# A change to a kernel

A Trainium2 kernel in raw Bass. Each change is traced through the code before it is run; then its result is given, and at the end why.

## The inputs

The reference program's inputs, by name, type and shape:

~~~text
x: float32 [16, 256, 1024]
ctx_2048: float32 [16, 256, 1024]
L0_attn_w_q: float32 [1024, 1024]
L0_attn_w_k: float32 [1024, 1024]
L0_attn_w_v: float32 [1024, 1024]
L0_attn_w_o: float32 [1024, 1024]
L0_ffn_A: float32 [8, 64, 1024]
L0_ffn_B: float32 [8, 1024, 64]
L0_ffn_Wr: float32 [8, 1024]
L0_ffn_br: float32 [8]
~~~

## The kernel

This version passes the check below. Parts that the changes do not touch are left out, as marked.

~~~python
from contextlib import ExitStack
import numpy as np
import concourse.bass as bass
from concourse import mybir
F32 = mybir.dt.float32
F16 = mybir.dt.float16
BF16 = mybir.dt.bfloat16
ALU = mybir.AluOpType
ACT = mybir.ActivationFunctionType
AX = mybir.AxisListType
P = 128
NB = 16
T = 256
NT = T // P
D = 1024
DT = D // P
H = 16
HD = D // H
NPAIR = H // 2
GROUP = 128
NG = D // GROUP
BANK = 512
NJ = 3
PVW = HD + 2
E = 8
R = 64
ER = E * R
ERT = ER // P
MASK = -1e30
NO_SCORE = 3e38
W_SCALE = 256.0
# ... lines 32 to 45 left out
def split_product(pe, out, lhs, rhs, n_tiles, part=None):
    for a in part or range(n_tiles):
        for k, (i, j) in enumerate(((0, 1), (1, 0), (0, 0))):
            last = pe.matmul(out, lhs(i, a), rhs(j, a), start=a == 0 and k == 0,
                             stop=a == n_tiles - 1 and k == 2)
    return last
# ... lines 52 to 79 left out
def program(nc, x, ctx, w_q, w_k, w_v, w_o, A, B, Wr, br, rope_cos, rope_sin, out):
    scratch = nc.dram_tensor("after_self_attention", (NB, T, D), F32, kind="Internal").ap()
    queries = nc.dram_tensor("queries", (NB, NT, P, 2 * D), F16, kind="Internal").ap()
    with ExitStack() as st:
        def sb(name, shape, dt=F32):
            return st.enter_context(nc.sbuf_tensor(name, shape, dt))
        ident = sb("ident", [P, P])
        mask = sb("mask", [P, 2 * P])
        ps_j = [st.enter_context(nc.psum_tensor(f"ps_j{k}", [P, BANK], F32)) for k in range(NJ)]
        ps_s = [st.enter_context(nc.psum_tensor(f"ps_s{k}", [P, BANK], F32)) for k in range(2)]
        ps_t = [st.enter_context(nc.psum_tensor(f"ps_t{k}", [P, BANK], F32)) for k in range(2)]
        ps_o = st.enter_context(nc.psum_tensor("ps_o", [P, BANK], F32))
# ... lines 92 to 109 stand in the diff
    ident, mask = consts
    ps_j, ps_s, ps_t, ps_ob = banks
# ... lines 112 to 132 stand in the diff
    prob = sb("prob", [P, 2, 3 * P])
    halves = sb("halves", [P, 2, 2, 3 * P], F16)
    probT = sb("probT", [P, 2, 2, 3, P], F16)
# ... lines 136 to 148 left out
    def staging(name, slots, pairs):
        with ExitStack() as tmp:
            return [tmp.enter_context(nc.sbuf_tensor(f"{n}_{name}", shape, dt)) for n, shape, dt in
# ... lines 152 to 154 left out
    woT = sb("wT3", [P, 2, DT, D], F16)
    last_set = staging("o", 2, 1)
# ... lines 157 to 162 stand in the diff
    q_t = queries.rearrange("b n p d -> (b n) p d")
    GP = NB * NPAIR
    SCORES, SUMS = 1, 2
    extra = {0: ("v", 0, 0), 1: ("v", 0, 2)}
    for b in range(NB):
# ... lines 168 to 172 left out
        if b > 0:
            extra[g + 4], extra[g + 5] = ("o", b - 1, 0), ("o", b - 1, 1)
        if b + 1 < NB:
# ... lines 176 to 184 stand in the diff
    for g in range(4):
# ... lines 186 to 188 left out
    NQKV = 3 * DT
    def tiles_at(g, k):
        return [number[c] for c in made[g][k:k + 1]] if g in made else []
    def staged(n):
        if n < NQKV:
            stage, below, sign, rows = first_set
            return stage[:, n % NS], below[:], sign[:, n % 2], rows[:, n % 2]
        stage, below, sign, rows = last_set
        return stage[:, n % 2], below[:], sign[:, 0], rows[:, 0]
# ... lines 198 to 201 left out
    order = []
# ... lines 203 to 206 left out
    place = {c: n for n, c in enumerate(order)}
    values = [c for c in order if c[0] == "v"]
    step_of = {c: g for g, c in extra.items()}
    NM = NT * NB
    x_load, q_load, q_store, stats_at, apply_at, split_at = {}, {}, {}, {}, {}, {}
    for m in range(2, NM):
        g, second = NPAIR * (m // 2 - 1), m % 2
        x_load[max(g + 3 if second else g - 2, -1)] = m
# ... lines 215 to 226 stand in the diff
    split = {c: n for n, c in enumerate(splits)}
    def in_xin(c):
        return c[1] != 1 if c[0] == "x" else c[1] in (NM - 3, NM - 1)
# ... lines 230 to 234 left out
    def bank(c):
        return ps_j[place[c] % NBANK]
    def ready(c):
        return place[c] + 1
    with st:
        def sem(name):
            return st.enter_context(nc.semaphore(name))
# ... lines 242 to 248 left out
        compared = sem("compared")
# ... lines 250 to 262 stand in the diff
        q2T_in = sem("q2T_in")
        res_in = [sem(f"res_in{k}") for k in range(2)]
        x1_out = [sem(f"x1_out{k}") for k in range(2)]
        q_out = sem("q_out")
        swapped = [sem(f"swapped{p}") for p in range(2)]
        j_ready = sem("j_ready")
# ... lines 269 to 283 left out
        v_hi = sem("v_hi")
# ... lines 285 to 289 left out
        yT_in = sem("yT_in")
# ... lines 291 to 293 left out
        zeroed = sem("zeroed")
        block = st.enter_context(nc.Block())
        def freed(c):
            if c[0] == "qk":
                return raw_done, c[1] + 1
            k = place[c] % NBANK
            return j_free[k], len([o for o in order[k:place[c] + 1:NBANK] if o[0] != "qk"])
# ... lines 301 to 307 left out
        def sum_stored(m):
            return x1_out[m % 2], 16 * (m // 2 + 1)
        def weights_loaded(n):
            if n < NQKV:
# ... lines 312 to 320 stand in the diff
                return [aT[:, i, 4 * j:4 * j + 4, bass.ts(k, P)] for i in range(2)]
            if c < 2 * ERT + DT:
                return [bT[:, i, :, bass.ts(c - 2 * ERT, P)] for i in range(2)]
# ... lines 324 to 326 left out
        def bank_of(c):
            to = halves_of(c)[0]
            n = to.shape[1] * to.shape[2]
            return bank(("w", 0, c))[:, 0:n].rearrange("p (a n) -> p a n", a=to.shape[1])
        def factor(c):
# ... lines 332 to 350 stand in the diff
                m, t = tiles[n]
                if NS <= n < NQKV:
# ... lines 353 to 357 left out
            def transpose_weights(n):
                m, t = tiles[n]
# ... lines 360 to 373 stand in the diff
            def transpose_tile(c):
# ... lines 375 to 377 left out
                if c[0] == "q":
                    if m > 0:
                        sp.wait_ge(q_out, 16 * m)
                    to = q2T[:]
                else:
                    if b > 1:
                        sp.wait_ge(j_ready, ready(("qk", NPAIR * (b - 1) - 1, 0)))
# ... lines 385 to 390 left out
            def load_sum(m):
                sp.wait_ge(x_lo, split[before(("q", m))] + 1)
                sp.dma_start(tile(("q", m)), x_t[m]).then_inc(sum_loaded(m)[0], 16)
            def store_sum(m):
                for j in (0, 1):
                    sp.wait_ge(*freed(("o", m // 2, 2 * (m % 2) + j)))
                sp.dma_start(scr_t[m], tile(("q", m))).then_inc(sum_stored(m)[0], 16)
            def transpose_y(b):
                sp.wait_ge(y_lo, NPAIR * b + NPAIR)
# ... lines 400 to 410 stand in the diff
                if g > 0:
# ... lines 412 to 428 left out
            for to, source in ((cos, rope_cos), (sin, rope_sin)):
                sp.dma_start(to[:], source).then_inc(tables_in, 16)
# ... lines 431 to 438 left out
            for g in range(GEND):
                if g in q_load:
                    load_sum(q_load[g])
                if g in x_load:
# ... lines 443 to 449 stand in the diff
                if g in q_store:
# ... lines 451 to 458 stand in the diff
                    transpose_weights(n)
                if 0 <= g - SCORES < GP:
                    transpose_probabilities(g - SCORES)
# ... lines 462 to 468 stand in the diff
        def _(pe):
            def claim(c):
                if place[c] >= NBANK:
                    pe.wait_ge(*freed(order[place[c] - NBANK]))
                return bank(c)
            def queries_and_keys(g):
                b, s = g // NPAIR, g % NPAIR
                to = claim(("qk", g, 0))
                if s == 0:
                    pe.wait_ge(*x_transposed(2 * b + 1))
                if b == 0:
                    for m in range(2):
                        pe.wait_ge(*weights_transposed(number[m, s]))
# ... lines 482 to 491 left out
            def weighted_sums(g):
# ... lines 493 to 502 left out
                last.then_inc(o_ready, 1)
            def product_of_values(c):
                b, j = c[1], c[2]
                to = claim(c)
                pe.wait_ge(*x_transposed(2 * b + j // 2))
                if b == 0 and j < 2:
                    for t in range(4):
                        pe.wait_ge(*weights_transposed(number[2, 4 * j + t]))
                split_product(pe, to[:], lambda i, a: xT[:, b % 2, i, a, bass.ts(j // 2, P)],
                              lambda i, a: wvT[:, i, a, bass.ts(j % 2, BANK)], DT) \
                    .then_inc(j_ready, 1)
            def out_projection(c):
                b, j = c[1], c[2]
# ... lines 516 to 522 stand in the diff
            def expert_transposes(c):
                to = claim(("w", 0, c))
                if c < 2 * ERT:
# ... lines 526 to 528 left out
                    for a in range(4):
                        last = pe.transpose(to[:, bass.ts(a, P)],
                                            a_in[:, k, bass.ts(4 * j + a, P)], ident[:])
                elif c < 2 * ERT + DT:
                    if c == 2 * ERT:
                        pe.wait_ge(b_loaded, 16 * DT)
# ... lines 535 to 567 left out
        def _(act):
            def scaled_rows(n):
                sign, rows = staged(n)[2:]
                act.wait_ge(signs, n + 1)
# ... lines 572 to 580 stand in the diff
                                              scale=scale[:, n % NS, g:g + 1])
                    last.then_inc(halved, 1)
            def high_ahead(c):
# ... lines 584 to 589 stand in the diff
                    act.wait_ge(*transposed(splits[split[c] - 1]))
                act.activation(xh[:, 0], tile(c), ACT.Copy).then_inc(x_hi, 1)
            def high_values(c):
                b, j = c[1], c[2]
                act.wait_ge(j_ready, ready(c))
                if b > 0:
                    act.wait_ge(o_ready, NPAIR * (b - 1) + 4 * (j % 2) + 4)
                act.activation(v[:, 0, j // 2, bass.ts(j % 2, H // 2), 0:HD],
                               bank(c)[:].rearrange("p (h d) -> p h d", d=HD),
                               ACT.Copy, scale=1.0 / W_SCALE).then_inc(v_hi, 1)
# ... lines 600 to 624 left out
            for g in range(GEND):
# ... lines 626 to 633 left out
                if 0 <= g - SCORES < GP:
                    probabilities(g - SCORES)
                for n in tiles_at(g, 1):
# ... lines 637 to 642 stand in the diff
                    scaled_rows(n)
        @block.gpsimd
        def _(pool):
# ... lines 646 to 651 stand in the diff
            def sines(g):
# ... lines 653 to 656 left out
            def low_y(g):
                pair = bass.ts(g % NPAIR, P)
                pool.wait_ge(y_hi, g + 1)
                pool.tensor_tensor(yh[:, :, 1, pair], y[:, g % 2], yh[:, :, 0, pair],
                                   ALU.subtract).then_inc(y_lo, 1)
# ... lines 662 to 671 left out
            pool.wait_ge(zeroed, 3)
# ... lines 673 to 677 left out
            for g in range(GEND):
# ... lines 679 to 682 left out
                if g in stats_at:
                    reciprocal_root(stats_at[g])
                if 0 <= g - SCORES < GP:
# ... lines 686 to 691 stand in the diff
                stage, below, sign, _ = staged(n)
# ... lines 693 to 698 left out
                if n >= NS:
                    dve.wait_ge(halved, 2 * (n - NS) + 2)
# ... lines 701 to 754 left out
            def add_projection(c):
                m = 2 * c[1] + c[2] // 2
                z = tile(("q", m))[:, bass.ts(c[2] % 2, BANK)]
                dve.wait_ge(j_ready, ready(c))
                dve.wait_ge(*sum_loaded(m))
                dve.scalar_tensor_tensor(z, bank(c)[:], 1.0 / W_SCALE, z, ALU.mult, ALU.add) \
                    .then_inc(freed(c)[0], 1)
# ... lines 762 to 803 left out
            for g in range(GEND):
# ... lines 805 to 822 left out
                if 0 <= g - SUMS < GP:
                    normalised(g - SUMS)
                for c in experts.get(g, []) if g == GP + 2 else []:
# ... lines 826 to 832 stand in the diff
    NBANK = len(ps_j)
    ps_o = ps_ob[:, 0:2 * NT * PVW].rearrange("p (e n d) -> p e n d", e=2, n=NT)
    ps_l = ps_ob[:, 2 * NT * PVW:2 * NT * PVW + NT * E].rearrange("p (n e) -> p n e", n=NT)
    st = ExitStack()
    def sb(name, shape, dt=F32):
        return st.enter_context(nc.sbuf_tensor(name, shape, dt))
    def sem(name):
        return st.enter_context(nc.semaphore(name))
    x_t = scratch.rearrange("b (n p) d -> b p n d", p=P)
    q_t = queries.rearrange("b n p d -> b p n d")
    ctx_t = ctx.rearrange("b (n p) d -> b p n d", p=P)
    out_t = out.rearrange("b (n p) d -> b p n d", p=P)
    GP = NB * NPAIR
    SUMS = 3
    FIRST, SECOND = range(DT // 2), range(DT // 2, DT)
# ... lines 848 to 855 left out
    GEND = NPAIR * (NB + 2)
# ... lines 857 to 859 left out
    LAST = ((("h", 0, 2),),
# ... lines 861 to 863 left out
            (("k", 2, -1), ("k", 3, -1), ("t", 1, 2), ("e", 0, 2)),
# ... lines 865 to 893 stand in the diff
        negmax = sb("negmax2", [P, 2, 2, NT])
        rinv = sb("rinv2", [P, 2, NT])
        stats_x2 = sb("stats_x2", [P, NT, 2, 6])
# ... lines 897 to 906 left out
        rank = sb("rank", [P, NT, E])
        best = sb("best", [P, NT])
        total = sb("total", [P, NT])
# ... lines 910 to 916 stand in the diff
        q_norm = sem("q_norm")
# ... lines 918 to 920 left out
        out_done = [sem(f"out_done{k}") for k in range(3)]
        j_ready = sem("j_ready2")
        j_free = [sem(f"j_free2_{k}") for k in range(NBANK)]
        hi_done = sem("hi_done2")
        v_hi = sem("v_hi2")
        v_done = sem("v_done2")
# ... lines 927 to 933 left out
        recip_done = sem("recip_done2")
        y_done = sem("y_done2")
# ... lines 936 to 944 left out
        zeroed = sem("zeroed2")
        block = st.enter_context(nc.Block())
# ... lines 947 to 953 stand in the diff
            return len([o for o in order[:place[c] + 1] if o[0] in "kxt"])
# ... lines 955 to 957 left out
        def _(sp):
# ... lines 959 to 965 left out
                    .then_inc(transposed(g)[0], 16)
# ... lines 967 to 988 stand in the diff
                    sp.dma_start(qT[(b + 1) % 2][:], q_t[b + 1]).then_inc(qT_in[(b + 1) % 2], 16)
# ... lines 990 to 995 stand in the diff
                transpose_probabilities(g)
            for f in range(NB - 3, NB):
                store(f)
            for k in range(3):
                sp.wait_ge(out_done[k], 16 * len(range(k, NB, 3)))
        @block.tensor
        def _(pe):
            def claim(c):
                if place[c] >= NBANK:
                    pe.wait_ge(*freed(order[place[c] - NBANK]))
                return bank(c)
# ... lines 1007 to 1013 left out
            def scores(g):
                b, t = g // NPAIR, g % NPAIR
                slot = b % 2
                if t == 0 and b > 0:
                    pe.wait_ge(*freed(("k", b, 3)))
# ... lines 1019 to 1024 left out
                causal_scores(pe, ps_s,
                              lambda i, r, n: qT[slot][r, n, bass.ts(DT * i + t, P)],
# ... lines 1027 to 1034 stand in the diff
                for e in range(2):
                    last = weights_times_values(pe, ps_o[:, e],
                                                lambda i, k: probT[:, g % 2, e, i, k],
                                                v[:, b % 2], 2 * t + e)
                last.then_inc(o_ready, 1)
            def logits(f):
                pe.wait_ge(*freed(("x", f, 3)))
                pe.wait_ge(y_done, min(NPAIR * (f + 2) - 1 - SUMS, GP))
                for n in range(NT):
                    last = split_product(pe, ps_l[:, n],
                                         lambda i, a: x3T[:, i, a, bass.ts(n, P)],
                                         lambda i, a: rT[:, i, a, :], DT)
                last.then_inc(l_ready, 1)
            def hidden(f, n, part):
# ... lines 1049 to 1051 left out
                if part is SECOND:
                    last.then_inc(j_ready, 1)
            def hidden_transposes(f, n):
                to = claim(("t", f, n))
                pe.wait_ge(*freed(("h", f, n)))
                for a in range(ERT):
                    last = pe.transpose(to[:, bass.ts(a, P)], hg[:, n, bass.ts(a, P)], ident[:])
                last.then_inc(j_ready, 1)
            def expert_out(f, j):
                n, half = j // 2, j % 2
                to = claim(("e", f, j))
                pe.wait_ge(*freed(("t", f, n)))
# ... lines 1064 to 1070 stand in the diff
                if g % NPAIR == NPAIR - 1 and 0 <= g // NPAIR - 1 < NB:
# ... lines 1072 to 1077 stand in the diff
                        transposes(kv, ("k", b, k))
                    elif kind == "x":
# ... lines 1080 to 1088 left out
        def _(act):
            def high(dst, c):
                act.wait_ge(j_ready, ready(c))
                act.activation(dst, bank(c)[:], ACT.Copy).then_inc(hi_done, 1)
            def pair(k):
                return slice(2 * k, 2 * k + 2)
            def high_of(c):
                kind, b, k = c
                if kind == "t":
                    return hT[:, 0, k]
# ... lines 1099 to 1106 stand in the diff
                               kv[:, n].rearrange("p (h d) -> p h d", d=HD),
                               ACT.Copy).then_inc(v_hi, 1)
            def norm_apply(f, a):
# ... lines 1110 to 1116 stand in the diff
                act.wait_ge(gating, 7 * f + 2)
# ... lines 1118 to 1128 left out
            def high_last_queries(n):
                act.wait_ge(q_norm, n + 1)
                act.activation(qh_last[:, n, 0], q_last[:, n], ACT.Copy).then_inc(q_hi, 1)
            for g in range(GEND):
# ... lines 1133 to 1137 left out
                if g < GP:
# ... lines 1139 to 1146 stand in the diff
                    values(r, 1)
# ... lines 1148 to 1154 left out
        def _(pool):
            def reciprocal_root(n):
                pool.wait_ge(ln_stat, 8 * n + 8)
                pool.tensor_tensor(rstd[:], rstd[:], minus_half[:], ALU.pow) \
                    .then_inc(ln_pow, 1)
                pool.wait_ge(ln_pow, 2 * n + 1)
# ... lines 1161 to 1167 stand in the diff
                    .then_inc(v_done, 1)
            def residual(g):
                b, t = g // NPAIR, g % NPAIR
                if t == 0:
# ... lines 1172 to 1178 stand in the diff
                    pool.wait_ge(prob_hi, 2 * g + e + 1)
                    pool.tensor_tensor(halves[:, g % 2, e, 1, :], prob[:, g % 2, e],
# ... lines 1181 to 1192 stand in the diff
                    .then_inc(q_pow, 1)
            def low_last_queries(n):
                pool.wait_ge(q_hi, n + 1)
                pool.tensor_tensor(qh_last[:, n, 1], q_last[:, n], qh_last[:, n, 0],
                                   ALU.subtract).then_inc(q_lo, 1)
            for g in range(GEND):
# ... lines 1199 to 1203 left out
                if 0 <= g - SUMS < GP:
# ... lines 1205 to 1212 stand in the diff
                    values(r + 1, 0)
                if s == 0 and 1 <= r < NB:
                    values(r, 1)
        @block.vector
# ... lines 1217 to 1223 stand in the diff
                    dve.wait_ge(ln_done, 2 * n)
                dve.wait_ge(ln_stat, 8 * n + 4)
                dve.memset(nothing[:], 0.0)
                for a in range(NT):
                    dve.bn_aggr(mv[:, a, :], stats_x2[:, a]).then_inc(ln_stat, 1)
# ... lines 1229 to 1233 left out
            def low(dst, hi, c):
                dve.wait_ge(hi_done, halves_done(c))
                src = bank(c)[:].rearrange("p (a n) -> p a n", a=hi.shape[1])
                dve.tensor_tensor(dst, src, hi, ALU.subtract).then_inc(freed(c)[0], 1)
            def low_pair(to, c):
                a = slice(2 * c[2], 2 * c[2] + 2)
# ... lines 1240 to 1246 stand in the diff
            def biased_logits(f):
                dve.wait_ge(l_ready, f + 1)
                if NPAIR * (f + 2) - 1 - SUMS < GP:
                    dve.wait_ge(o_ready, NPAIR * (f + 2) - SUMS)
                dve.scalar_tensor_tensor(
                    logit[:], ps_l, 1.0 / E_SCALE,
                    bias[:].unsqueeze(1).broadcast_to([P, NT, E]),
                    ALU.mult, ALU.add).then_inc(l_read, 1)
# ... lines 1255 to 1277 left out
            def gated(f, n):
# ... lines 1279 to 1282 left out
                dve.tensor_tensor(hg[:, n].rearrange("p (e r) -> p e r", e=E),
                                  bank(c)[:].rearrange("p (e r) -> p e r", e=E),
                                  gate[:, n].unsqueeze(2).broadcast_to([P, E, R]),
                                  ALU.mult).then_inc(freed(c)[0], 1)
# ... lines 1287 to 1293 left out
            def normalised(g):
                b, t = g // NPAIR, g % NPAIR
                dve.wait_ge(o_ready, g + 1)
                dve.reciprocal(rinv[:], ps_o[:, :, :, HD]).then_inc(recip_done, 1)
                if t == 0 and b > 2:
# ... lines 1299 to 1305 stand in the diff
            def last_stats():
                dve.wait_ge(x1_in, 16 * NB)
                for n in range(NT):
                    for j in range(2):
                        dve.bn_stats(q_stats[:, n, j, :],
                                     x1[:, (NB - 1) % 2, n, bass.ts(j, BANK)]).then_inc(q_stat, 1)
# ... lines 1312 to 1316 left out
                dve.tensor_scalar(q_rstd[:], q_mv[:, :, 1], LN_EPS, float(HD), ALU.add,
                                  ALU.mult).then_inc(q_stat, 1)
            def last_queries(n):
# ... lines 1320 to 1326 stand in the diff
                    maxima(g)
                if r == NB - 2 and s >= NPAIR - NT:
                    last_queries(s - (NPAIR - NT))
                if s == 7 and 0 <= r - 1 < NB:
# ... lines 1331 to 1336 stand in the diff
                    elif kind == "x":
                        low_pair(x3T, ("x", b, k))
# ... lines 1339 to 1380 left out
~~~

## The check

Each version is built for the chip and then run in the instruction-level simulator with its race detector on. The run must end, and the outputs must be finite and agree with the reference within bounds. A version can fail by a data race, a semaphore race, a deadlock, NaN or inf, wrong values, a read of memory that it has not written, or a refusal by the build. The simulator fills memory that was never written with NaN and refuses most reads of bytes that still belong to an earlier tile. The race detector takes semaphore waits and drains, with what follows from them, as order. Queue order serves between TensorE's matmuls and transposes, except in the row-tile case below; on another engine it does not order a compute instruction's write after an earlier compute instruction's read, whatever the distance. It also counts as data races, when nothing orders them, two engines on one PSUM bank and 32-partition quadrant, reads included; two matmuls from different row tiles of one tiling mode into one bank and quadrant; and two Pool instructions in which different Q7 cores both read or both write the same 16 partitions, the cores being counted from each operand's start partition. A wait on an engine's compute instruction covers its earlier compute instructions. Most reads of SBUF or PSUM bytes last written under another tensor's name are refused, padding included.

## Change 1, to the kernel above

~~~diff
--- before.py
+++ after.py
@@ -92,18 +92,23 @@
         banks = (ps_j, ps_s, ps_t, ps_o)
         consts = (ident, mask)
         with ExitStack() as tmp:
-            begun = second_half_inputs(nc, tmp, "ahead")
-        self_attention(nc, consts, banks, (w_q, w_k, w_v, w_o), rope_cos, rope_sin, x, scratch,
-                       queries, A, B, Wr, br, ctx, begun)
-        second_half(nc, consts, banks, scratch, queries, ctx, begun, out)
-def second_half_inputs(nc, st, name):
+            begun = second_half_inputs(nc, tmp, "ahead",
+                                       (("a_in", [P, ERT, D]), ("b_in", [P, DT, ER]),
+                                        ("r_in", [E, D])))
+        yT_last = st.enter_context(nc.semaphore("yT_last"))
+        left = self_attention(nc, consts, banks, (w_q, w_k, w_v, w_o), rope_cos, rope_sin, x,
+                              scratch, queries, A, B, Wr, br, ctx, begun, yT_last)
+        second_half(nc, consts, banks, scratch, queries, ctx, begun, left, yT_last, out)
+def second_half_inputs(nc, st, name, between):
     def sb(what, shape, dt=F32):
         return st.enter_context(nc.sbuf_tensor(f"{what}_{name}", shape, dt))
-    return (sb("aT", [P, 2, DT, ER], F16), sb("bT", [P, 2, ERT, D], F16), sb("kv", [P, NT, D]),
+    kept = [sb("aT", [P, 2, DT, ER], F16), sb("bT", [P, 2, ERT, D], F16), sb("kv", [P, NT, D]),
             sb("rT", [P, 2, DT, E], F16), sb("bias", [P, E]), sb("rank_of", [P, E]),
-            sb("kT", [P, 2, 2, DT, T], F16), sb("qT0", [P, NT, 2 * D], F16))
+            sb("kT", [P, 2, 2, DT, T], F16), sb("qT0", [P, NT, 2 * D], F16)]
+    inner = [sb(*b) for b in between]
+    return kept + [sb("v2", [P, 2, 2, NT, H, HD + 1], F16)] + inner
 def self_attention(nc, consts, banks, mats, rope_cos, rope_sin, x, scratch, queries, A, B, Wr, br,
-                   ctx, begun):
+                   ctx, begun, yT_last):
     st = ExitStack()
     def sb(name, shape, dt=F32):
         return st.enter_context(nc.sbuf_tensor(name, shape, dt))
@@ -112,21 +117,15 @@
     ps_j = ps_j + ps_t
     ps_o = ps_ob[:, 0:2 * NT * PVW].rearrange("p (e n d) -> p e n d", e=2, n=NT)
     NBANK = len(ps_j)
-    with ExitStack() as tmp:
-        second_half_inputs(nc, tmp, "place")
-        a_in = tmp.enter_context(nc.sbuf_tensor("a_in", [P, ERT, D], F32))
-        b_in = tmp.enter_context(nc.sbuf_tensor("b_in", [P, DT, ER], F32))
-        r_in = tmp.enter_context(nc.sbuf_tensor("r_in", [E, D], F32))
-    aT, bT, kv, rT, bias, rank_of, kT, qT0 = begun
+    aT, bT, kv, rT, bias, rank_of, kT, qT0, v2, a_in, b_in, r_in = begun
     wqT, wkT, wvT = [sb(f"wT{m}", [P, 2, DT, D], F16) for m in range(3)]
     xT = sb("xT", [P, 2, 2, DT, T], F16)
-    xin = sb("xin", [P, D])
+    v = sb("v", [P, 2, NT, H, HD + 1], F16)
     cos = sb("cos", [P, T])
     sin = sb("sin", [P, T])
     xh = sb("xh", [P, 2, D], F16)
     y = sb("y", [P, 2, NT, P])
     yh = sb("yh", [P, NT, 2, D], F16)
-    v = sb("v", [P, 2, NT, H, HD + 1], F16)
     raw = sb("raw", [P, 2, 2, T])
     swp = sb("swp", [P, 2, T])
     qk = sb("qk", [P, 2, 2, T], F16)
@@ -157,6 +156,7 @@
     yT = sb("yT", [P, 2, DT, T], F16)
     q2T = sb("q2T", [P, 2 * DT, P], F16)
     xres = sb("xres", [P, 2, BANK])
+    xin = sb("xin", [P, D])
     wT = (wqT, wkT, wvT, woT)
     x_t = x.rearrange("b (n p) d -> (b n) p d", p=P)
     scr_t = scratch.rearrange("b (n p) d -> (b n) p d", p=P)
@@ -176,9 +176,7 @@
             extra[g + 6], extra[g + 7] = ("v", b + 1, 0), ("v", b + 1, 2)
         else:
             extra[g + 6], extra[g + 7] = ("o", b - 1, 2), ("o", b - 1, 3)
-    for j in range(4):
-        extra[GP + 3 + j] = ("o", NB - 1, j)
-    GEND = GP + 12
+    GEND = GP + 4
     made = {-1: [(2, 0), (2, 1), (2, 2), (2, 3), (0, 0), (1, 0), (0, 1), (1, 1)]}
     for g in range(NPAIR - 2):
         made[g] = [(0, g + 2), (1, g + 2)] + ([(2, 4 + g)] if g < 4 else [])
@@ -215,12 +213,12 @@
         stats_at[g + 4 if second else g - 1] = ("x", m)
         apply_at[g + 5 if second else g] = ("x", m)
         split_at[g + 5 if second else g + 2] = ("x", m)
-    for m in range(NM):
+    for m in range(NM - NT):
         g = step_of["o", m // 2, 2 * (m % 2) + 1]
-        q_load[g - 2 if m >= NM - 3 else g - 1] = m
+        q_load[g - 2 if m == NM - 3 else g - 1] = m
         q_store[g + 1] = m
-        if m < NM - NT:
-            stats_at[g + 1], apply_at[g + 2], split_at[g + 2] = ("q", m), ("q", m), ("q", m)
+        stats_at[g + 1], apply_at[g + 2], split_at[g + 2] = ("q", m), ("q", m), ("q", m)
+    q_load[GP], q_load[GP + 2] = NM - 2, NM - 1
     norms = [("x", 0), ("x", 1)] + [stats_at[g] for g in sorted(stats_at)]
     splits = [("x", 0), ("x", 1)] + [split_at[g] for g in sorted(split_at)]
     norm = {c: n for n, c in enumerate(norms)}
@@ -250,13 +248,14 @@
         signs = sem("signs")
         halved = sem("halved")
         wT_in = [sem(f"wT_in{p}") for p in range(2)]
-        woT_in = sem("woT_in")
+        woT_in = [sem(f"woT_in{i}") for i in range(2)]
         a_loaded = [sem(f"a_loaded{k}") for k in range(ERT)]
         b_loaded = sem("b_loaded")
         r_loaded = sem("r_loaded")
         kv_in = sem("kv_in")
         begun_in = sem("begun_in")
         ahead_hi = sem("ahead_hi")
+        first_hi = sem("first_hi")
         x_first = [sem(f"x_first{k}") for k in range(2)]
         x_in = sem("x_in")
         xT_in = [sem(f"xT_in{k}") for k in range(2)]
@@ -312,9 +311,9 @@
                 return w_in[n % NS], 16 * (n // NS + 1)
             return wo_in[n % 2], 16 * ((n - NQKV) // 2 + 1)
         def weights_transposed(n):
-            if n < NQKV:
-                return wT_in[n % 2], 16 * (n // 2 + 1)
-            return woT_in, 16 * (n - NQKV + 1)
+            return wT_in[n % 2], 16 * (n // 2 + 1)
+        def half_transposed(n, i):
+            return woT_in[i], 16 * (n - NQKV + 1)
         def halves_of(c):
             if c < 2 * ERT:
                 k, j = c // 2, c % 2
@@ -332,19 +331,19 @@
             return E_SCALE if c < NX else 1.0
         @block.sync
         def _(sp):
-            def load_experts():
+            def load_experts(a, b):
                 sp.wait_ge(j_ready, ready(("v", NB - 1, 3)))
                 rows = A.rearrange("e r d -> (e r) d")
-                for k in range(ERT):
+                for k in a:
                     sp.dma_start(a_in[:, k], rows[k * P:k * P + P]).then_inc(a_loaded[k], 16)
-                for k in range(DT):
+                for k in b:
                     sp.dma_start(b_in[:, k].rearrange("p (e r) -> p e r", e=E),
                                  B[:, k * P:k * P + P, :].rearrange("e p r -> p e r")) \
                         .then_inc(b_loaded, 16)
-                sp.dma_start(r_in[:], Wr).then_inc(r_loaded, 16)
             def load_first():
                 sp.wait_ge(j_ready, ready(("qk", GP - 1, 0)))
                 sp.dma_start(kv[:], ctx[0].rearrange("(n p) d -> p n d", p=P)).then_inc(kv_in, 16)
+                sp.dma_start(r_in[:], Wr).then_inc(r_loaded, 16)
                 sp.dma_start(qT0[:], queries[0].rearrange("n p d -> p n d")).then_inc(begun_in, 16)
                 sp.dma_start(bias[:], br.partition_broadcast(P)).then_inc(begun_in, 16)
             def load_weights(n):
@@ -360,14 +359,20 @@
                 if n == NQKV:
                     for k in (1, 2):
                         sp.wait_ge(*weights_transposed(NQKV - k))
-                sp.wait_ge(halved, 2 * n + 2)
-                sp.dma_start_transpose(
-                    wT[m][:, :, :, bass.ts(t, P)].rearrange("p i a o -> p (i a) o"),
-                    staged(n)[3].rearrange("p i d -> p (i d)")) \
-                    .then_inc(weights_transposed(n)[0], 16)
                 after = n + NS if n < NQKV else n + 2
                 if n < NQKV - NS or NQKV <= n < 4 * DT - 2:
                     load_weights(after)
+                to = wT[m][:, :, :, bass.ts(t, P)]
+                if n < NQKV:
+                    sp.wait_ge(halved, 2 * n + 2)
+                    sp.dma_start_transpose(to.rearrange("p i a o -> p (i a) o"),
+                                           staged(n)[3].rearrange("p i d -> p (i d)")) \
+                        .then_inc(weights_transposed(n)[0], 16)
+                else:
+                    for i in range(2):
+                        sp.wait_ge(halved, 2 * n + i + 1)
+                        sp.dma_start_transpose(to[:, i], staged(n)[3][:, i]) \
+                            .then_inc(half_transposed(n, i)[0], 16)
             def load_x(m):
                 sp.wait_ge(x_lo, split[before(("x", m))] + 1)
                 sp.dma_start(xin[:], x_t[m]).then_inc(x_in, 16)
@@ -400,11 +405,13 @@
                 if b > 0:
                     sp.wait_ge(j_ready, ready(("o", b - 1, 3)))
                 else:
-                    sp.wait_ge(*weights_transposed(4 * DT - 1))
+                    for i in range(2):
+                        sp.wait_ge(*half_transposed(4 * DT - 1, i))
                 for n in range(NT):
                     sp.dma_start_transpose(
                         yT[:, :, :, bass.ts(n, P)].rearrange("p i a q -> p (i a) q"),
-                        yh[:, n].rearrange("p i d -> p (i d)")).then_inc(yT_in, 16)
+                        yh[:, n].rearrange("p i d -> p (i d)")) \
+                        .then_inc(yT_in if b < NB - 1 else yT_last, 16)
             def swap(g):
                 p = g % 2
                 sp.wait_ge(raw_done, g + 1)
@@ -443,7 +450,7 @@
                     load_x(x_load[g])
                 if g - 1 in split_at:
                     transpose_tile(split_at[g - 1])
-                if g % NPAIR == 2 and NPAIR < g < GEND - NPAIR:
+                if g % NPAIR == 2 and g > NPAIR:
                     transpose_y(g // NPAIR - 1)
                 if g - 2 in split_at and split_at[g - 2][0] == "q":
                     store_queries(split_at[g - 2][1])
@@ -451,8 +458,9 @@
                     store_sum(q_store[g])
                 if g < GP:
                     swap(g)
-                if g == GP - 4:
-                    load_experts()
+                if GP - 4 <= g < GP:
+                    load_experts(*((range(2), ()), (range(2, ERT), ()), ((), range(4)),
+                                   ((), range(4, DT)))[g - GP + 4])
                 if g == GP:
                     load_first()
                 for n in tiles_at(g, 0):
@@ -462,7 +470,8 @@
                 for n in tiles_at(g, 1) + tiles_at(g, 2):
                     transpose_weights(n)
             for k in range(2):
-                sp.wait_ge(x1_out[k], 16 * NB)
+                sp.wait_ge(x1_out[k], 16 * (NB - 1))
+                sp.wait_ge(res_in[k], 16 * NB)
             sp.wait_ge(q_out, 16 * (NM - NT))
             sp.wait_ge(begun_in, 32)
         @block.tensor
@@ -516,7 +525,8 @@
                 to = claim(c)
                 pe.wait_ge(yT_in, 32 * (b + 1))
                 if b == 0 and j == 0:
-                    pe.wait_ge(*weights_transposed(4 * DT - 1))
+                    for i in range(2):
+                        pe.wait_ge(*half_transposed(4 * DT - 1, i))
                 split_product(pe, to[:], lambda i, a: yT[:, i, a, bass.ts(j // 2, P)],
                               lambda i, a: woT[:, i, a, bass.ts(j % 2, BANK)], DT) \
                     .then_inc(j_ready, 1)
@@ -572,9 +582,9 @@
                 act.wait_ge(low_done, n + 1)
                 if 1 < n < NQKV:
                     act.wait_ge(*weights_transposed(n - 2))
-                if n > NQKV:
-                    act.wait_ge(*weights_transposed(n - 1))
                 for i, scale in ((0, scaleW), (1, low)):
+                    if n > NQKV:
+                        act.wait_ge(*half_transposed(n - 1, i))
                     for g in range(NG):
                         cols = bass.ts(g, GROUP)
                         last = act.activation(rows[:, i, cols], sign[:, cols], ACT.Copy,
@@ -584,6 +594,12 @@
                 act.wait_ge(j_ready, ready(("w", 0, c)))
                 act.activation(halves_of(c)[0], bank_of(c), ACT.Copy, scale=factor(c)) \
                     .then_inc(ahead_hi, 1)
+            def high_first_values(n):
+                if n == 0:
+                    act.wait_ge(kv_in, 16)
+                act.activation(v2[:, 0, 0, n, :, 0:HD],
+                               kv[:, n].rearrange("p (h d) -> p h d", d=HD), ACT.Copy) \
+                    .then_inc(first_hi, 1)
             def high_tile(c):
                 act.wait_ge(ln_done, norm[c] + 1)
                 if split[c] > 0:
@@ -637,6 +653,8 @@
                     scaled_rows(n)
                 for c in experts.get(g, []):
                     high_ahead(c)
+                for n in range(NT) if g == GP + 1 else ():
+                    high_first_values(n)
                 if g in split_at:
                     high_tile(split_at[g])
                 for n in tiles_at(g, 2):
@@ -646,6 +664,14 @@
             def reciprocal_root(c):
                 pool.wait_ge(ln_stat, 4 * norm[c] + 4)
                 pool.tensor_tensor(rstd[:], rstd[:], minus_half[:], ALU.pow).then_inc(ln_pow, 1)
+            def low_first_values(n):
+                pool.wait_ge(first_hi, n + 1)
+                if n == 0:
+                    pool.memset(v2[:, 0, 0, :, :, HD:HD + 1], 1.0)
+                    pool.memset(v2[:, 0, 1, :, :, HD:HD + 1], 0.0)
+                pool.tensor_tensor(v2[:, 0, 1, n, :, 0:HD],
+                                   kv[:, n].rearrange("p (h d) -> p h d", d=HD),
+                                   v2[:, 0, 0, n, :, 0:HD], ALU.subtract)
             def low_tile(c):
                 pool.wait_ge(x_hi, split[c] + 1)
                 pool.tensor_tensor(xh[:, 1], tile(c), xh[:, 0], ALU.subtract).then_inc(x_lo, 1)
@@ -686,6 +712,8 @@
                     low_probabilities(g - SCORES)
                 if g in split_at:
                     low_tile(split_at[g])
+                for n in range(NT) if g == GP + 1 else ():
+                    low_first_values(n)
         @block.vector
         def _(dve):
             def ternary(n):
@@ -826,7 +854,8 @@
                     low_ahead(c)
                 for n in tiles_at(g, 2):
                     ternary(n)
-def second_half(nc, consts, banks, scratch, queries, ctx, begun, out):
+    return woT, yT, (xres[:].rearrange("p k i -> p (k i)"), xin[:])
+def second_half(nc, consts, banks, scratch, queries, ctx, begun, left, yT_last, out):
     ident, mask = consts
     ps_j, ps_s, ps_t, ps_ob = banks
     ps_j = ps_j + ps_t
@@ -865,29 +894,32 @@
             (("e", 1, 2),),
             tuple(("x", k, 1) for k in range(4)) + (("e", 2, 2),),
             (("e", 3, 2), ("gate", 0, 1)))
+    PARTS = 14
+    woT, yT, sums = left
+    out_parts = {g: [(u // DT, u % DT) for u in range(2 * NT * DT * (g - 1) // PARTS,
+                                                      2 * NT * DT * g // PARTS)]
+                 for g in range(1, PARTS + 1)}
+    out_added = {max(g for g in out_parts if j in [c[0] for c in out_parts[g]]): j
+                 for j in range(2 * NT)}
     def listed(table, g):
         return [(c[0], g // NPAIR - c[2], c[1]) + c[3:] for c in table[g % NPAIR]
                 if 0 <= g // NPAIR - c[2] < NB]
     order = []
     for g in range(GEND):
+        order += [("o", NB - 1, j) for j, a in out_parts.get(g, []) if a == 0]
         order += [c[0:3] for c in listed(EXTRA, g) if c[3] is not SECOND]
     place = {c: n for n, c in enumerate(order)}
     with st:
-        second_half_inputs(nc, st, "kept")
-        aT, bT, kv, rT, bias, rank_of, kT, qT0 = begun
-        qT = [qT0, sb("qT1", [P, NT, 2 * D], F16)]
-        v = sb("v2", [P, 2, 2, NT, H, HD + 1], F16)
-        x1 = sb("x1", [P, 2, NT, D])
-        q_last = sb("q_last", [P, NT, D])
-        qh_last = sb("qh_last", [P, NT, 2, D], F16)
+        aT, bT, kv, rT, bias, rank_of, kT, qT0, v = begun[0:9]
+        qT1, x1, x2_0, hg = second_half_inputs(
+            nc, st, "kept", (("qT1", [P, NT, 2 * D], F16), ("x1", [P, 2, NT, D]),
+                             ("x2_0", [P, NT, D]), ("hg", [P, NT, ER])))[9:]
+        qT = [qT0, qT1]
         q_stats = sb("q_stats", [P, NT, 2, 6])
         q_mv = sb("q_mv", [P, NT, 2])
         q_rstd = sb("q_rstd", [P, NT])
-        x2 = sb("x2", [P, 3, NT, D])
         x3 = sb("x3", [P, NT, D])
         x3T = sb("x3T", [P, 2, DT, T], F16)
-        hg = sb("hg", [P, NT, ER])
-        hT = sb("hT", [P, 2, NT, ERT, P], F16)
         prob = sb("prob2", [P, 2, 2, 3 * P])
         halves = sb("halves2", [P, 2, 2, 2, 3 * P], F16)
         probT = sb("probT2", [P, 2, 2, 2, 3, P], F16)
@@ -910,7 +942,15 @@
         weight = sb("weight", [P, NT])
         onehot = sb("onehot", [P, NT, E])
         gate = sb("gate", [P, NT, E])
+        x2_1 = sb("x2_1", [P, NT, D])
+        sb("unused", [P, 2 * D + 512])
+        x2 = [x2_0, x2_1, sb("x2_2", [P, NT, D])]
+        hT = sb("hT", [P, 2, NT, ERT, P], F16)
+        q_last = sb("q_last", [P, NT, D])
+        qh_last = sb("qh_last", [P, NT, 2, D], F16)
         ctx_in, x1_in = sem("ctx_in"), sem("x1_in")
+        sums_out = sem("sums_out")
+        out_ready = sem("out_ready")
         q_last_in = sem("q_last_in")
         q_stat = sem("q_stat")
         q_pow = sem("q_pow")
@@ -947,7 +987,7 @@
         def bank(c):
             return ps_j[place[c] % NBANK]
         def ready(c):
-            return place[c] + 1
+            return len([o for o in order[:place[c] + 1] if o[0] != "o"])
         def freed(c):
             return j_free[place[c] % NBANK], place[c] // NBANK + 1
         def halves_done(c):
@@ -967,22 +1007,28 @@
             def store(f):
                 for j in range(4):
                     sp.wait_ge(*freed(("e", f, j)))
-                sp.dma_start(out_t[f], x2[:, f % 3]).then_inc(out_done[f % 3], 16)
+                sp.dma_start(out_t[f], x2[f % 3][:]).then_inc(out_done[f % 3], 16)
             def transpose_last_queries(n):
                 sp.wait_ge(q_lo, n + 1)
                 sp.dma_start_transpose(qT[(NB - 1) % 2][:, n].rearrange("p (a q) -> p a q", q=P),
                                        qh_last[:, n].rearrange("p i d -> p (i d)")) \
                     .then_inc(q_last_in, 16)
+            def store_sum(n):
+                for j in (2 * n, 2 * n + 1):
+                    sp.wait_ge(*freed(("o", NB - 1, j)))
+                sp.dma_start(x_t[NB - 1][:, n], sums[n]).then_inc(sums_out, 16)
+            sp.dma_start(kv[:], ctx_t[1]).then_inc(ctx_in, 16)
             sp.dma_start(x1[:, 0], x_t[0]).then_inc(x1_in, 16)
             for g in range(GP):
                 b, s = g // NPAIR, g % NPAIR
-                if s == 1 and b + 1 < NB:
-                    if b > 0:
-                        sp.wait_ge(j_ready, ready(("k", b, 3)))
-                    sp.wait_ge(v_done, 2 * b + 2)
+                if s == 1 and 0 < b < NB - 1:
+                    sp.wait_ge(j_ready, ready(("k", b, 3)))
+                    sp.wait_ge(v_done, 2 * b)
                     sp.dma_start(kv[:], ctx_t[b + 1]).then_inc(ctx_in, 16)
                 if s == 0 and b >= 3:
                     store(b - 3)
+                if g - 1 in out_added and out_added[g - 1] % 2:
+                    store_sum(out_added[g - 1] // 2)
                 if s == 2 and b + 2 < NB:
                     if b > 0:
                         sp.wait_ge(s_ready, H * b)
@@ -990,6 +1036,8 @@
                 if s == 4 and b + 1 < NB:
                     if b > 0:
                         sp.wait_ge(x2_done, NPAIR * b)
+                    if b == NB - 2:
+                        sp.wait_ge(sums_out, 16 * NT)
                     sp.dma_start(x1[:, (b + 1) % 2], x_t[b + 1]).then_inc(x1_in, 16)
                 if b == NB - 2 and s >= NPAIR - NT:
                     transpose_last_queries(s - (NPAIR - NT))
@@ -1027,8 +1075,8 @@
                               lambda i, r: kT[r, slot, i, t], s_ready)
             def weighted_sums(g):
                 b, t = g // NPAIR, g % NPAIR
-                if t == 0:
-                    pe.wait_ge(v_done, 2 * b + 2)
+                if t == 0 and b > 0:
+                    pe.wait_ge(v_done, 2 * b)
                 if g > 0:
                     pe.wait_ge(y_done, g)
                 pe.wait_ge(*transposed(g))
@@ -1064,7 +1112,15 @@
                 split_product(pe, to[:], lambda i, a: hT[:, i, n, a, :],
                               lambda i, a: bT[:, i, a, bass.ts(half, BANK)], ERT) \
                     .then_inc(j_ready, 1)
-            pe.wait_ge(zeroed, 5 + E)
+            def out_projection(j, a):
+                to = claim(("o", NB - 1, j)) if a == 0 else bank(("o", NB - 1, j))
+                if (j, a) == (0, 0):
+                    pe.wait_ge(yT_last, 16 * NT)
+                last = split_product(pe, to[:], lambda i, a: yT[:, i, a, bass.ts(j // 2, P)],
+                                     lambda i, a: woT[:, i, a, bass.ts(j % 2, BANK)], DT, (a,))
+                if a == DT - 1:
+                    last.then_inc(out_ready, 1)
+            pe.wait_ge(zeroed, 3 + E)
             for g in range(GEND):
                 if g < GP:
                     scores(g)
@@ -1072,6 +1128,8 @@
                     logits(g // NPAIR - 1)
                 if 0 <= g - SUMS < GP:
                     weighted_sums(g - SUMS)
+                for j, a in out_parts.get(g, []):
+                    out_projection(j, a)
                 for kind, b, k, part in listed(EXTRA, g):
                     if kind == "k":
                         pe.wait_ge(ctx_in, 16 * b)
@@ -1099,8 +1157,7 @@
                 to = x3T if kind == "x" else kT[:, b % 2]
                 return to[:, 0, pair(k), :]
             def values(b, n):
-                if b > 0:
-                    act.wait_ge(ctx_in, 16 * b)
+                act.wait_ge(ctx_in, 16 * b)
                 if b > 1:
                     act.wait_ge(o_ready, NPAIR * (b - 1))
                 act.activation(v[:, b % 2, 0, n, :, 0:HD],
@@ -1110,7 +1167,7 @@
                 act.wait_ge(ln_pow, 2 * f + 2)
                 if f > 0:
                     act.wait_ge(j_ready, ready(("x", f - 1, 3)))
-                act.activation(x3[:, a, :], x2[:, f % 3, a, :], ACT.Identity,
+                act.activation(x3[:, a, :], x2[f % 3][:, a, :], ACT.Identity,
                                scale=rstd[:, a:a + 1], bias=offset[:, a:a + 1]) \
                     .then_inc(ln_done, 1)
             def gate_exp(f):
@@ -1139,8 +1196,6 @@
                     probabilities(g)
                 for c in listed(HIGH_BEHIND, g):
                     high(high_of(c), c)
-                if g < NT:
-                    values(0, g)
                 if r == NB - 2 and s >= NPAIR - NT:
                     high_last_queries(s - (NPAIR - NT))
                 if s == 0 and 1 <= r < NB:
@@ -1161,7 +1216,7 @@
                 pool.tensor_tensor(offset[:], minus_mean[:], rstd[:], ALU.mult) \
                     .then_inc(ln_pow, 1)
             def values(b, n):
-                pool.wait_ge(v_hi, 2 * b + n + 1)
+                pool.wait_ge(v_hi, 2 * b + n - 1)
                 pool.tensor_tensor(v[:, b % 2, 1, n, :, 0:HD],
                                    kv[:, n].rearrange("p (h d) -> p h d", d=HD),
                                    v[:, b % 2, 0, n, :, 0:HD], ALU.subtract) \
@@ -1172,7 +1227,7 @@
                     pool.wait_ge(x1_in, 16 * (b + 1))
                 pool.wait_ge(y_done, g + 1)
                 pair = bass.ts(t, P)
-                pool.tensor_tensor(x2[:, b % 3, :, pair], x2[:, b % 3, :, pair],
+                pool.tensor_tensor(x2[b % 3][:, :, pair], x2[b % 3][:, :, pair],
                                    x1[:, b % 2, :, pair], ALU.add).then_inc(x2_done, 1)
             def low_probabilities(g):
                 for e in range(2):
@@ -1181,12 +1236,11 @@
                                        halves[:, g % 2, e, 0, :],
                                        ALU.subtract).then_inc(prob_lo, 1)
             pool.memset(minus_half[:], -0.5).then_inc(zeroed, 1)
-            for b in range(2):
-                pool.memset(v[:, b, 0, :, :, HD:HD + 1], 1.0).then_inc(zeroed, 1)
-                pool.memset(v[:, b, 1, :, :, HD:HD + 1], 0.0).then_inc(zeroed, 1)
+            pool.memset(v[:, 1, 0, :, :, HD:HD + 1], 1.0).then_inc(zeroed, 1)
+            pool.memset(v[:, 1, 1, :, :, HD:HD + 1], 0.0).then_inc(zeroed, 1)
             for e in range(E):
                 pool.memset(rank_of[:, e:e + 1], float(E - e)).then_inc(zeroed, 1)
-            pool.wait_ge(zeroed, 5 + E)
+            pool.wait_ge(zeroed, 3 + E)
             def last_root():
                 pool.wait_ge(q_stat, 3 * NT + 1)
                 pool.tensor_tensor(q_rstd[:], q_rstd[:], minus_half[:], ALU.pow) \
@@ -1205,8 +1259,6 @@
                     residual(g - SUMS)
                 if g < GP:
                     low_probabilities(g)
-                if g < NT:
-                    values(0, g)
                 if r == NB - 2 and s >= NPAIR - NT:
                     low_last_queries(s - (NPAIR - NT))
                 if s == 7 and r + 1 < NB:
@@ -1217,7 +1269,7 @@
         def _(dve):
             def half_stats(f, j):
                 for a in range(NT):
-                    dve.bn_stats(stats_x2[:, a, j, :], x2[:, f % 3, a, bass.ts(j, BANK)]) \
+                    dve.bn_stats(stats_x2[:, a, j, :], x2[f % 3][:, a, bass.ts(j, BANK)]) \
                         .then_inc(ln_stat, 1)
             def norm_sums(n):
                 if n > 0:
@@ -1240,7 +1292,7 @@
                 low(to[:, 1, a, :], to[:, 0, a, :], c)
             def add_expert_out(f, j):
                 c = ("e", f, j)
-                z = x2[:, f % 3, j // 2, bass.ts(j % 2, BANK)]
+                z = x2[f % 3][:, j // 2, bass.ts(j % 2, BANK)]
                 dve.wait_ge(j_ready, ready(c))
                 dve.scalar_tensor_tensor(z, bank(c)[:], 1.0 / (E_SCALE * R), z,
                                          ALU.mult, ALU.add).then_inc(freed(c)[0], 1)
@@ -1299,7 +1351,7 @@
                     dve.wait_ge(out_done[b % 3], 16 * (b // 3))
                 dve.wait_ge(recip_done, g + 1)
                 dve.tensor_tensor(
-                    x2[:, b % 3, :, bass.ts(t, P)].rearrange("p n (e d) -> p e n d", e=2),
+                    x2[b % 3][:, :, bass.ts(t, P)].rearrange("p n (e d) -> p e n d", e=2),
                     ps_o[:, :, :, 0:HD],
                     rinv[:].unsqueeze(3).broadcast_to([P, 2, NT, HD]),
                     ALU.mult).then_inc(y_done, 1)
@@ -1320,7 +1372,13 @@
                 dve.wait_ge(q_pow, 1)
                 dve.tensor_scalar(q_last[:, n], x1[:, (NB - 1) % 2, n], q_mv[:, n, 0:1],
                                   q_rstd[:, n:n + 1], ALU.subtract, ALU.mult).then_inc(q_norm, 1)
-            dve.wait_ge(zeroed, 5 + E)
+            def add_projection(j):
+                c = ("o", NB - 1, j)
+                z = sums[j // 2][:, bass.ts(j % 2, BANK)]
+                dve.wait_ge(out_ready, j + 1)
+                dve.scalar_tensor_tensor(z, bank(c)[:], 1.0 / W_SCALE, z, ALU.mult, ALU.add) \
+                    .then_inc(freed(c)[0], 1)
+            dve.wait_ge(zeroed, 3 + E)
             for g in range(GEND):
                 r, s = g // NPAIR, g % NPAIR
                 if g < GP:
@@ -1331,6 +1389,8 @@
                     biased_logits(r - 1)
                 if 0 <= g - SUMS < GP:
                     normalised(g - SUMS)
+                if g in out_added:
+                    add_projection(out_added[g])
                 for kind, b, k in listed(LAST, g):
                     if kind == "k":
                         low_pair(kT[:, b % 2], ("k", b, k))
~~~

### Trace

1. The diff, in order.
- `second_half_inputs` gains `between` and `v2`; `begun` now also holds `a_in`, `b_in`, `r_in`. The new semaphore `yT_last` is passed to both halves.
- `xin` moves behind `xres`; `v` moves before `cos`.
- `o(15, j)` leaves the first half, with `GEND = GP + 4` and `q_load[GP]`, `q_load[GP + 2]`.
- `woT_in` becomes two semaphores, one per half; `first_hi` is new.
- `load_experts` is split over four steps; the `r_in` load moves to `load_first`.
- The transposes of `wo` are halved; the `transpose_y` of batch 15 counts on `yT_last`; the end waits of SP change.
- ACT and Pool write `v2[:, 0]` at `GP + 1`.
- The second half gets `left`, `out_parts`, a new layout, `x2` as a list, and `out_projection`, `add_projection`, `store_sum`.
- `values(0, ·)` is dropped, and the counts of `v_done`, `v_hi` and `zeroed` shift.

2. Is `v2` at one address in both halves? `kept`: 16384 + 16384 + 8192 + 256 + 32 + 32 + 16384 + 8192 = 65856. First `between`: 16384 + 16384 + 4096 = 36864. Second: `qT1` 8192 + `x1` 16384 + `x2_0` 8192 + `hg` 4096 = 36864. `v2` is at 102720–119360 both times, and both halves use the handle from `begun`, so the name agrees too. Closed.

3. Does the early `v2[:, 0]` (102720–111040) hit live first-half data? `wqT`, `wkT`, `wvT` end at 98304 and `xT` runs to 114688. ACT waits `kv_in` 16, and SP issues that load after `j_ready` of `("qk", GP - 1, 0)`, the last listed qk product; the `v` products precede it through `load_experts`. Pool waits `first_hi`. `r_in` at 98624–102720 lies in `xT` slot 0, batch 14, behind the same wait. `a_in` and `b_in` cover `wvT` and 320 bytes of that slot, behind `v(15, 3)`. Closed.

4. Counts of `v_done`: Pool now increments it only for b ≥ 1, two per batch, so batch b ends at 2b. `weighted_sums` waits `2 * b` and the `kv` reload waits `2 * b`; `v_hi` wants `2 * b + n - 1`, which is 2 for b = 1, n = 1. `ctx_in` is 16 after the up-front load of `ctx_t[1]`, and `values(1, ·)` waits 16. `zeroed`: 1 + 2 + 8 = 11 = 3 + E. Closed.

5. Does moving `xin` collide with staging? `woT` starts near 156800 + S, S being the small tensors on omitted lines. Then `yT` 189568, `q2T` 197760, `xres` 201856, `xin` 205952 (each + S). The staging shapes are left out, so that overlay is not judged. The space total is unchanged by the move.

6. Batch 15's sums: m = 30 goes to `xres`, m = 31 to `xin`, as `in_xin` says, matching `left`. `split_at` for m = 29 is 127 + 2 = 129; its load is at 130, its transpose at 130 and its query store at 131 < `GEND` = 132. `res_in[k]` is waited to `16 * NB` at the end of SP. Closed as far as printed.

7. Bank counts: `order` now holds `o` entries; `ready` leaves them out because `out_projection` increments `out_ready` instead of `j_ready`. `freed` uses `place`, and `add_projection` increments `freed(c)[0]`. DVE reads the bank after `out_ready` j + 1, given by the last matmul of the group. `split_product` with `part=(a,)` starts at a = 0 only and stops at a = 7. `out_added` steps are where a = 7 falls. Closed.

8. Transposes at the block boundary. `transpose_y(15)` is issued at g = 130, reads `yh` and counts on `yT_last`. Who waits for it? In the first half `o(15, j)` is gone and PE no longer waits there. The end of SP waits `x1_out`, `res_in`, `q_out`, `begun_in`; none is `yT_last`. The only wait is in PE's `out_projection(0, 0)`, at step 1 of the second half.

9. Is `yh` overwritten before that? First half: `xT` ends 114688, `v` 123008, `cos` and `sin` 125056, `xh` 129152, `y` 131200, `yh` 131200–139392. Second half: `v2` ends 119360, the q statistics take 120, `x3` ends about 127672, `x3T` about 135864, `prob2` runs about 135864–142008. So `prob2` covers the upper end of `yh`, chiefly the n = 1 rows, with several KiB of overlap that padding cannot remove.

10. Is the write to `prob2` at g = 0 ordered after the DMA read? `probabilities(0)` on ACT runs after the scores of g = 0, which PE issues before any `out_projection`; nothing printed there waits on `yT_last`. Could `q_out` cover it, as a later DMA from SP? The Trainium skill's DMA page says completion is not FIFO per issuing engine, so a later store's semaphore says nothing about all engines of the earlier transpose. The read of `yh` and the write of `prob2` stay unordered.

11. Where do the second half's late tensors fall? `x2_1` starts at 119480 + 16384 + 18432 = 154296 + S2 and ends at 162488 + S2, S2 being its small tensors. `woT` starts at 156800 + S. The first half totals about 211584 + S with `ident` and `mask`; against about 212992 usable bytes (SBUF page) S is at most about 1408, so `x2_1` overlaps the front of `woT`.

12. Is that overlap live? `normalised(8)` at g = 11 writes `x2_1[:, n, 0:128]`; for n = 1 that is near offset 1592 + S2 − S in `woT`. PE runs u = 22, 23, 24 at g = 11, so (3, 0) reads offsets 1024–2048 after `weighted_sums(8)` has given `o_ready` 9. DVE waits only for that `o_ready`. For S2 − S between about −1080 and 456 this is a second unordered pair. The exact small tensors are left out, so it is likely, not certain.

13. `x2_2`, `hT`, `q_last`, `qh_last` also lie over `woT` and `yT`. `x2_2` is first written at g = 19 after `o_ready` 17, past PE's step 14; `q_last` is first written at g = 118. Closed.

14. Weighing: counts, slots and names agree. The missing wait on `yT_last` before `prob2` reuses `yh` is met first, at step 0 of the second half, and does not depend on S. The `x2_1` over `woT` overlap comes later and is a race as well. Both are unordered accesses to SBUF, so the forecast is a data race; the doubt left is whether the block's end drains outstanding DMAs, together with the unseen sizes.

Verdict before the run: it fails with a data race (chance of passing: 27 in 100).

### Result

The version failed with a data race.

~~~text
RaceCondition: Single-core race (core 0)
WRITE(x2_1) without proper synchronization with prior op READ(wT3) which is PE instruction #13444, but this WRITE is only synchronized with PE instructions through #13436.
Prior Instruction I-25952 :  PE Matmult out=[dt.float32@ps_j2_set:[[512, 128], [1, 512]]] in=[dt.float16@wT3_set+512:[[16384, 128], [1, 512]], dt.float16@yT_set+2176:[[4096, 128], [1, 128]]] start_tensor_calc=False stop_tensor_calc=False tile_size=(128, 128) tile_position=(0, 0) 
Current Instruction I-36450 : DVE TensorTensor wait:S[recip_done2]>=9 out=[dt.float32@x2_1_set:[[2048, 128], [64, 2], [1024, 2], [1, 64]]] in=[dt.float32@ps_o_set:[[512, 128], [66, 4], [1, 64]], dt.float32@rinv2_set:[[4, 128], [1, 4], [0, 64]]] op=AluOpType.mult  update:S[y_done2]++1
  F
~~~

## Trying a fix

Step 12 found it: the `x2_1` write is `normalised(8)` (`recip_done2` 9), and PE #13444, reading `wT3_set+512` with `yT_set+2176`, is (3, 0), past #13436. A repair must put every `woT` read before that `o_ready`; a later DVE wait would deadlock.

~~~diff
--- before.py
+++ after.py
@@ -895,5 +895,5 @@
             tuple(("x", k, 1) for k in range(4)) + (("e", 2, 2),),
             (("e", 3, 2), ("gate", 0, 1)))
-    PARTS = 14
+    PARTS = 10
     woT, yT, sums = left
     out_parts = {g: [(u // DT, u % DT) for u in range(2 * NT * DT * (g - 1) // PARTS,
~~~

With ten parts the 32 pieces end in PE step 10, before `weighted_sums(8)` in step 11, so `o_ready` 9 covers every read of `woT` and `yT`. The adds fall in steps 3, 5, 8 and 10, still distinct, and memory is unchanged. The new risk is the bank order: `o` claims move earlier among entries of the unprinted `EXTRA`. Only the `k` products should share those steps, so a deadlock looks unlikely; a later hidden fault remains possible. Chance of passing: 80 in 100.

The patched version passed the check.

The run confirms that ending the projection at g = 10 closes the race; on a chip it was not run. It cures the fault; the projection is now spread over ten attention steps instead of fourteen. "must put every `woT` read before that `o_ready`" is false: moving `x2_1` off `woT` would also serve. "a later DVE wait would deadlock" holds for the whole projection; it need not hold for unit 24 alone, which PE issues in step 11, before it waits for `y_done` 9. `EXTRA` was guessed at.

## Why change 1 failed

The rule comes from the check: an engine write must be ordered, by semaphore waits or drains and what follows from them, after the other engine's earlier read of those bytes, and an engine's increment does not cover what that engine issues after it. The Trainium skill's page "Trainium Architecture — The Big Picture" calls unsynced concurrent access to the same memory a real hazard, so a chip could corrupt batch 15's projection (not run). In the kernel before the change `o(15, j)` ran in the first half.

The trace in hindsight. The outcome was ranked first by a wrong cause, `yT_last`; step 12 named the reported pair as likely only.

Step 10, "stay unordered", and step 14, "is met first" and "Both are unordered": the run stopped at g = 11 on `x2_1`, past the `prob2` write of g = 0. The patched version adds no wait there, keeps the layout, and passed. Step 10 also dismisses `q_out` too fast: within one ring a later packet's write comes after an earlier packet's read, so the query store of m = 29, issued behind the transposes at g = 131 and waited for through `q_out`, can cover the read of `yh` on every ring that both use. Whether this orders the pair rests on lines that are not printed.

Step 6, "its load is at 130": m = 29 equals NM - 3, so `q_load` is 127 - 2 = 125.

Steps 5, 11 and 12 rest on left-out small tensors; the message settles that the overlap in steps 11 and 12 is real.

To carry over. When work that reads a kept buffer is spread over later steps, lay each new tensor's byte range over that buffer and check that what orders each write on the shared bytes, a wait or a drain, also covers the earlier reads of those bytes. Issue order within a step matters: the increment before the read does not cover it.
